# A change to a kernel

A Trainium2 kernel in raw Bass. Each change is traced through the code before it is run; then its result is given, and at the end why.

## The inputs

From the reference program:

~~~python
kernel_name = 'mk_conv_attn_hybrid_d2_conv_nchw128_340f67'
~~~

The reference program's inputs, by name, type and shape:

~~~text
x: float32 [8, 128, 64, 64]
L0_conv_W_in: float32 [128, 512]
L0_conv_conv_w: float32 [256, 2]
L0_conv_conv_b: float32 [256]
L0_conv_W_x: float32 [256, 40]
L0_conv_W_dt: float32 [8, 256]
L0_conv_b_dt: float32 [256]
L0_conv_A_log: float32 [256, 16]
L0_conv_D: float32 [256]
L0_conv_W_out: float32 [256, 128]
L0_conv_gn_gamma: float32 [128]
L0_conv_gn_beta: float32 [128]
L1_attn_W1: float32 [256, 16]
L1_attn_b1: float32 [16]
L1_attn_w2: float32 [16, 1]
L1_attn_b2: float32 [1]
L1_ffn_gate_w: float32 [64, 128]
L1_ffn_gate_b: float32 [64]
L1_ffn_weight1: float32 [64, 129, 512]
L1_ffn_weight2: float32 [64, 513, 128]
~~~

## The kernel

This version passes the check below. Parts that the changes do not touch are left out, as marked.

~~~python
from contextlib import ExitStack
import concourse.bass as bass
from concourse import mybir
ALU = mybir.AluOpType
ACT = mybir.ActivationFunctionType
AX = mybir.AxisListType
F32 = mybir.dt.float32
C = 128
L = 4096
DI = 256
NS = 16
T = 1024
NCH = L // T
SUP = 2048
NA = 16
NE = 64
# ... lines 17 to 20 left out
NDX = 6
NG32 = DI // 8
# ... lines 23 to 27 left out
class Sem:
    def __init__(self, handle):
        self.h, self.n, self.at = handle, 0, {}
    def tick(self, key, step=1):
# ... lines 32 to 37 stand in the diff
    def wait_ge(self, sem, key):
        value = sem.at[key] if key in sem.at or self.e is not COUNTING else 1
        if self.passed.get(sem, 0) < value:
            self.e.wait_ge(sem.h, value)
            self.passed[sem] = value
# ... lines 43 to 46 left out
    tensor_tensor = tensor_scalar = scalar_tensor_tensor = tensor_tensor_scan = tensor_copy = op
    tensor_reduce = bn_stats = bn_aggr = reciprocal = max = match_replace = memset = affine_select = op
COUNTING = Counting()
# ... lines 50 to 56 stand in the diff
            ("SP", "xl xo go bo xr do eo B C rt rx v0 mvo nl to xs fs fl xn el t1o xto lgo gl Gx bias W")):
        for _op in _ops.split():
            ENGINE[_op] = _engine
    TOOK = {"x2": 0.7, "z2": 0.62, "d3": 1.1, "l1": 4.7, "q": 1.16, "t2a": 0.65, "G1a": 3.8, "avv": 0.72, "dnv": 0.75,
# ... lines 61 to 63 left out
            "e3v": 1.65, "e4a": 0.72, "e4v": 0.77, "G0": 4.6, "G1": 2.5, "G1b": 4.4, "G1c": 4.4, "G1d": 4.7,
            "G3v": 0.72, "G4": 0.5, "x1": 2.1, "z1": 1.05, "d1": 2.1, "d2": 1.05, "y": 2.1, "mo": 2.1, "g2": 0.3,
# ... lines 66 to 71 stand in the diff
    RANK = {"S": 0, "ex": 0, "F": 0, "avv": 0, "dnv": 0, "q": 1, "av": 1, "dn": 1, "y": 2, "T": 5, "T4": 5,
            "rt": 0, "rx": 0, "B": 0, "C": 0, "e0": 1, "e0v": 1, "e1": 1, "e1v": 1, "x3": 2, "z3": 2, "d1v": 2,
            "d2v": 2, "d2n": 2, "d4": 2, "k1": 2}
    LAND, STORE, LOAD, SEM = 9.5, 3.0, 4.0, 0.15
    def __init__(self, NB):
        self.NB = NB
        self.order, self.bank, self.uses = [], {}, [0] * 8
        self.misc, self.closer, self.sums = [5, 6, 7], {}, 0
        self.slot, self.slot_before, self.users, self.ring = {}, {}, [None] * NTH, 0
        self.half, self.half_before = [None, None], {}
        self.ex_before, self.ex_user = {}, [None, None]
        self.e_before, self.last_e = {}, [None, None, None]
        self.xn_use, self.xn_last = {}, []
        self.needs, self.ends, self.clock = {}, {}, dict.fromkeys(("ACT", "DVE", "PE", "SP"), 0.0)
        self.bank4 = None
        names = ["T", "F", "S", "ex", "av", "avv", "convl", "x1", "conv", "gate", "low", "soft", "out", "rt", "rx", "BC", "q",
                 "scan", "y", "v", "vl", "norm", "nl", "pro0", "pro1", "fl", "xn", "el", "ea", "eb", "side", "gl", "Gx", "W"]
        self.streams = {n: [] for n in names}
        for b in range(NB):
            for g in range(NCH):
                self.project(b, g)
            self.scan(b)
            self.norm(b)
        for b in range(NB):
            for I in (1, 0):
                self.attention(b, I)
                self.epilogue(b, I)
        for a in range(NB // 2):
            self.gate(a)
        self.add("W", "bias", after=[("e1v", NB - 1, 0, 3)])
        for gi in range(NW):
            self.add("W", "W", gi, after=[("Gx", NB // 2 - 1, 0), ("dn", NB - 1, 0, 7)])
        self.run()
        self.tail()
    def add(self, stream, op, *k, after=()):
        st = (op, *k)
        assert st not in self.needs, st
        self.needs[st] = [x if isinstance(x[1], (int, float)) and isinstance(x[0], tuple) else (x, self.SEM)
# ... lines 110 to 115 stand in the diff
        add, last = self.add, 2 * g + 1
        n = NCH * NG32
        gone, normed = [], b - 2 if b >= 2 and g == 0 else 0 if b == 1 and g == 1 else -1
        if normed >= 0:
            gone = [(op, normed, kk) for kk in T0_ORDER[6:] for op in ("p4g", "p4f")] + [
# ... lines 121 to 126 left out
        for s in (2 * g, 2 * g + 1):
# ... lines 128 to 148 left out
            add("low", "d1", b, s, after=[("x3", b, s, 1)])
            add("low", "d1v", b, s, after=[("d1", b, s)] + (
                [("d2", *prev, 1), (("bo", *prev), self.STORE)] if has else []))
            two = (b, s - 2) if s > 1 else (b - 1, s + 6)
# ... lines 153 to 163 stand in the diff
        add("soft", "k1", b, last, after=[("l1", b, g)])
        add("soft", "do", b, last, after=[("k1", b, last)])
        add("soft", "eo", b, last, after=[("k1", b, last)])
# ... lines 167 to 174 left out
        add, n = self.add, NCH * NG32
# ... lines 176 to 216 left out
        add, NB = self.add, self.NB
# ... lines 218 to 251 left out
        add = self.add
# ... lines 253 to 281 left out
        add, m2 = self.add, jb % 2
# ... lines 283 to 292 left out
        pair, before = jb // 2, (b - 1, 0) if I else (b, 1)
        lo = max(0, (jb - 1) * 128 - I * SUP)
        wait = 1.4 if (jb - 1) * 128 >= I * SUP else 0.2
# ... lines 296 to 307 left out
        add, n = self.add, 8 * (I + 1) - 1
# ... lines 309 to 331 left out
        add = lambda *x, **k: self.add("side", *x, **k)
# ... lines 333 to 350 left out
        self.bank[key] = (i, self.uses[i])
        self.uses[i] += 1
    def bank_for(self, st):
# ... lines 354 to 357 left out
        found = [self.emptied(i) for i in self.misc]
        found = [f for f in found if f]
        return min(found, key=lambda f: f[1]) if found else None
    def emptied(self, i):
# ... lines 362 to 365 left out
    def run(self):
        heads = {n: 0 for n in self.streams}
        left = sum(len(x) for x in self.streams.values())
        while left:
            found = {}
            for name, todo in self.streams.items():
                if heads[name] == len(todo):
                    continue
                st = todo[heads[name]]
                at = 0.0
                for dep, late in self.needs[st]:
                    if dep not in self.ends:
                        break
                    at = max(at, self.ends[dep] + late)
                else:
                    if st[0] in self.EMPTIES or st[0] == "y":
                        bank = self.bank_for(st)
# ... lines 383 to 389 stand in the diff
            engine = min(start, key=lambda e: start[e])
            able = [f for f in found[engine] if f[0] <= start[engine] + 0.01]
            _, _, name, st = min(able, key=lambda f: (f[1], f[0]))
# ... lines 393 to 396 left out
    def put(self, st, start):
# ... lines 398 to 401 left out
        if op in self.EMPTIES:
            i, _ = self.bank_for(st)
# ... lines 404 to 414 left out
    def took(self, op, *k):
        if op in ("T", "T4", "F", "S", "ex"):
            _, I, jb = k[:3]
            w = SUP - max(0, jb * 128 - I * SUP)
            return {"T": 0.19 + 0.000833 * w, "T4": 0.2 + 0.00333 * w, "F": 0.84 + 0.0021 * w, "S": 0.1 + 0.00205 * w,
                    "ex": 0.22 + 0.000833 * w}[op]
# ... lines 421 to 426 stand in the diff
    def slots(self, key, w):
        if w > 1024:
# ... lines 429 to 440 left out
    def tail(self):
        NB = self.NB
# ... lines 443 to 467 left out
def hybrid_kernel(nc, NB, x, W_in, conv_w, conv_b, W_x, W_dt, b_dt, A_log, D, W_out, gn_gamma, gn_beta,
                  W1, b1, w2, b2, gate_w, gate_b, we1, we2, out):
    ctx = ExitStack()
    with ctx:
        def sb(name, shape, dt=F32):
            return ctx.enter_context(nc.sbuf_tensor(name, shape, dt))
        TR = ctx.enter_context(nc.psum_tensor("banks", [128, 8, 512], F32))
        def dram(name, shape):
            return nc.dram_tensor(name, shape, F32, kind="Internal").ap()
# ... lines 477 to 484 left out
        ident = sb("ident", [128, 128])
# ... lines 486 to 489 left out
        Wx = sb("Wx", [128, 2, 40])
        Wdt = sb("Wdt", [128, DI])
        Wo = sb("Wo", [128, 4, C])
        sel = sb("sel", [128, 4, 32])
        W1f = sb("W1f", [128, 8, NA])
        W1g = sb("W1g", [128, 8, NA])
        w2b = sb("w2b", [128, 4, 32])
        gw = sb("gw", [128, NE])
        gmask = sb("gmask", [128, 4])
        rmask = sb("rmask", [128, 8])
        cb = sb("cb", [128, 2])
        cbh = sb("cbh", [128, 2])
        bdt = sb("bdt", [128, 2])
        Dv = sb("Dv", [128, 4])
        An = sb("An", [128, NG32])
        gam = sb("gam", [128, 2])
        b1r = sb("b1r", [128, 1])
        w2r = sb("w2r", [128, 1])
# ... lines 508 to 513 stand in the diff
            a = top[0]
            top[0] += n
            assert top[0] <= ARENA, top[0]
# ... lines 517 to 520 left out
        DXR = [cut(T) for _ in range(NDX)]
# ... lines 522 to 526 left out
        BC = cut(512)
        shared = top[0]
        TZ, XC = halves(cut(T)), halves(cut(T))
        EV, MV2 = cut(2 * T), cut(2 * T)
        E8, MB = ([halves(v[:, T * e:T * e + T]) for e in range(2)] for v in (EV, MV2))
# ... lines 532 to 538 left out
        TH = [cut(SUP) for _ in range(NTH)]
# ... lines 540 to 544 left out
        EPa = [cut(512) for _ in range(2)]
        EPb, EPd = cut(512), cut(512)
        ST = cut(NG32)
# ... lines 548 to 556 left out
        wxl = TH[3][:, 0:2 * 40].rearrange("p (k n) -> p k n", k=2)
        w1l = TH[4][:, 0:2 * NA].rearrange("p (k n) -> p k n", k=2)
        al = TH[5][:, 0:NG32]
# ... lines 560 to 566 left out
        PT = arena[:, 18432:18432 + NE * NB].rearrange("p (e b) -> p e b", b=NB)
# ... lines 568 to 580 left out
        plan = Plan(NB)
        ORDER, BANK = plan.order, plan.bank
# ... lines 583 to 591 stand in the diff
            S(n) for n in ("pad_ve", "x_in", "xc_out", "gt_out", "bc_out", "xr_in"))
        dt_out, dx_out, b_in, mo_out, mo_in, t0x_in, t0_out, xn_out, f_out, xn_in, t0l_in, t1_out = (
            several(n) for n in ("dt_out", "dx_out", "b_in", "mo_out", "mo_in", "t0x_in", "t0_out", "xn_out", "f_out",
                                 "xn_in", "t0l_in", "t1_out"))
        dt_in, dx_in, f_in = several("dt_in", NDT), several("dx_in", NDX), several("f_in", 8)
        c_in, yg_in, x2_out, lg_out = (S(n) for n in ("c_in", "yg_in", "x2_out", "lg_out"))
        tanh, score, exped, masked, filled_th = (S(n) for n in ("tanh", "score", "exped", "masked", "th_filled"))
        xth, zth, soft_ac, ln_ac, decay, t0_ac = (S(n) for n in ("xth", "zth", "soft_ac", "ln_ac", "decay", "t0_ac"))
# ... lines 600 to 605 stand in the diff
            S("lgl_in"), [S("xt_in0"), S("xt_in1")], S("top_ve"), S("gexp_ac"))
        bias_in, w_in, gelu_ac, oe_ve = (
            S("bias_in"), [S(f"w_in{i}") for i in range(NW)], S("gelu_ac"), S("oe_ve"))
# ... lines 609 to 627 left out
        def group(w):
            u, gg = w // 8, PERM[w % 8]
            return w // NG32, 8 * (u % 4) + gg, gg
        def dt_slot(b, w):
            return (b * NCH * NG32 + w) % NDT
        def dx_slot(b, w):
            return (b * NCH * NG32 + w) % NDX
# ... lines 635 to 645 left out
        def written(q_, *key):
            i, u = BANK[key]
            q_.wait_ge(filled[i], u + 1)
        def evacuated(q_, *key):
            i, u = BANK[key]
            q_.wait_ge(emptied[i], u + 1)
        def piece_before(b, t, back):
            return (b, t - back) if t >= back else (b - 1, t - back + 8)
        def shared_left(q_, b):
            if b + 1 < NB:
                s = 2 * plan.early(b + 1) - 1
                for x in (s - 1, s):
                    q_.wait_ge(dt_out[x % 2], (b + 1, x))
                    q_.wait_ge(dx_out[x % 2], (b + 1, x))
# ... lines 660 to 668 left out
        def tensor(e):
            q_ = Waits(e)
            def opened(key):
                i, u = BANK[key]
# ... lines 673 to 683 stand in the diff
                    t = e.transpose(TR[:, i, 128 * j:128 * j + 128], src[j], ident[:, :])
                t.then_inc(f.h, f.tick(u))
            for op, *k in ORDER:
# ... lines 687 to 695 left out
                elif op == "z1":
                    b, t, h = k
                    i, f, u = opened((op, *k))
# ... lines 699 to 704 stand in the diff
                    e.matmul(TR[0:40, i, :], Wx[:, 0, :], XC[:, 0, :], start=True, stop=False)
                    e.matmul(TR[0:40, i, :], Wx[:, 1, :], XC[:, 1, :], start=False, stop=True).then_inc(f.h, f.tick(u))
                elif op == "d2":
                    b, t, h = k
                    evacuated(q_, "d1", b, t)
                    i, f, u = opened((op, *k))
                    e.matmul(TR[:, i, :], Wdt[32:40, h * 128:h * 128 + 128], BC[32:40, :], start=True,
# ... lines 712 to 717 stand in the diff
                        for w in (2 * p, 2 * p + 1):
                            _, _, gg = group(w)
# ... lines 720 to 863 left out
                elif op in ("H", "O"):
# ... lines 865 to 881 left out
                    if go >= 0:
# ... lines 883 to 894 left out
                        e.transpose(TR[:, i, 0:128], OR, ident[:, :]).then_inc(f.h, f.tick(u))
# ... lines 896 to 901 left out
                elif op == "oe":
# ... lines 903 to 905 left out
                    e.transpose(TR[:, i, 0:128], acc[:, 2 * a * NE:2 * a * NE + 2 * NE],
                                ident[:, :]).then_inc(f.h, f.tick(u))
                elif op == "fo":
# ... lines 909 to 911 left out
                    for c in range(8):
                        i, f, u = opened(("fo", b, c))
                        e.matmul(TR[:, i, :], OE[lo:lo + NE, 128 * (b // 2):128 * (b // 2) + 128],
                                 MTs[b // 2][lo:lo + NE, chunk(c)], start=True, stop=True).then_inc(f.h, f.tick(u))
        def vector(e):
            q_ = Waits(e)
            def full(key):
# ... lines 919 to 952 stand in the diff
                    v = e.bn_stats(B4[n][:, j, :], TR[:, i, 128 * j:128 * j + 128])
                v.then_inc(bn_ve.h, bn_ve.tick((*key, "s")))
# ... lines 955 to 958 left out
            def normed(key, n, dst):
# ... lines 960 to 964 left out
                v.then_inc(emptied[i].h, emptied[i].tick(u + 1))
            for op, *k in ORDER:
                if op == "x0":
                    b = k[0]
                    if b:
                        written(q_, "z1", b - 1, 7, 1)
                    e.memset(XS[:, 0:1], 0.0).then_inc(pad_ve.h, pad_ve.tick(b))
# ... lines 972 to 980 stand in the diff
                elif op == "z3":
                    b, t, h = k
                    i, f, u = full(("z1", *k))
# ... lines 984 to 989 stand in the diff
                    if t or b:
                        q_.wait_ge(bc_out, piece_before(b, t, 1))
                    e.tensor_copy(BC[0:40, :], TR[0:40, i, :]).then_inc(f.h, f.tick(u))
                elif op == "d2v":
                    b, t, h = k
                    i, f, u = full(("d2", *k))
                    if t > 1 or b:
                        q_.wait_ge(dt_out[t % 2], piece_before(b, t, 2))
# ... lines 998 to 1001 left out
                elif op == "d2n":
                    b, t = k
                    s = t % 2
                    if t > 1 or b:
                        q_.wait_ge(dx_out[s], piece_before(b, t, 2))
                    for h in range(2):
                        evacuated(q_, "d2", *k, h)
                    e.tensor_scalar(MB[s], E8[s], 0.0, None, ALU.max).then_inc(soft_ve.h, soft_ve.tick((*k, "max")))
                    q_.wait_ge(soft_ve, (*k, "max"))
                    e.scalar_tensor_tensor(out=E8[s], in0=MB[s], scalar=-2.0, in1=E8[s], op0=ALU.mult,
                                           op1=ALU.add).then_inc(soft_ve.h, soft_ve.tick((*k, "neg")))
# ... lines 1013 to 1023 stand in the diff
                elif op == "k1":
                    b, t = k
                    s = t % 2
                    q_.wait_ge(ln_ac, (b, t // 2))
                    e.tensor_tensor(E8[s], E8[s], MB[s], ALU.add).then_inc(dt_ve.h, dt_ve.tick((*k, "dt")))
# ... lines 1029 to 1031 left out
                    e.tensor_tensor(MB[s], XC if s else TZ, E8[s], ALU.mult).then_inc(dt_ve.h, dt_ve.tick(tuple(k)))
                elif op == "u":
                    b, w = k
                    c, _, _ = group(w)
# ... lines 1036 to 1038 left out
                    e.tensor_tensor(DXR[x], DXR[x], BR[c % 2], ALU.mult).then_inc(u_ve.h, u_ve.tick(tuple(k)))
                elif op == "h":
                    b, w = k
                    c, g, _ = group(w)
                    x = dx_slot(b, w)
# ... lines 1044 to 1050 stand in the diff
                    b, w = k
                    _, g, _ = group(w)
                    q_.wait_ge(scan_ve, tuple(k))
                    e.tensor_copy(ST[:, g:g + 1], DXR[dx_slot(b, w)][:, T - 1:T]).then_inc(st_ve.h,
                                                                                         st_ve.tick(tuple(k)))
                elif op == "c":
                    b, w = k
                    c, _, _ = group(w)
# ... lines 1059 to 1065 stand in the diff
                    b, n = k
                    i, f, u = full(("y", *k))
                    kb = n % 4
                    q_.wait_ge(yg_in, (*k, "gate"))
                    e.scalar_tensor_tensor(out=YZ[kb], in0=YZ[kb], scalar=Dv[:, kb:kb + 1], in1=TR[:, i, :],
                                           op0=ALU.mult, op1=ALU.add).then_inc(f.h, f.tick(u))
                    q_.wait_ge(f, u)
                    e.tensor_tensor(YZ[kb], YZ[kb], GT, ALU.mult).then_inc(gate_ve.h, gate_ve.tick(tuple(k)))
# ... lines 1074 to 1335 left out
                elif op == "fo":
# ... lines 1337 to 1339 left out
                    for c in range(8):
                        i, f, u = full(("fo", b, c))
                        e.tensor_tensor(t_[:, chunk(c)], t_[:, chunk(c)], TR[:, i, :],
# ... lines 1343 to 1351 stand in the diff
                    if t % 2 == 0 and h == 0:
                        norm_left(q_, b, t // 2)
                    if t or b:
                        before = piece_before(b, t, 1)
                        written(q_, "d1", *before)
                        q_.wait_ge(xc_out, before)
# ... lines 1358 to 1365 stand in the diff
                        q_.wait_ge(soft_ve, (b, t - 1))
                    elif t or b:
                        q_.wait_ge(dt_ve, piece_before(b, t, 2))
                    written(q_, "z1", *k)
                    e.activation(TZ[:, h, :], TR[:, BANK[("z1", *k)][0], :], ACT.Tanh,
# ... lines 1371 to 1378 stand in the diff
                    e.activation(EV, EV, ACT.Ln, bias=1.0).then_inc(ln_ac.h, ln_ac.tick((b, g)))
                elif op == "q":
# ... lines 1381 to 1386 stand in the diff
                elif op == "t2a":
                    b, n = k
# ... lines 1389 to 1392 left out
                    e.activation(TT[s], M[s], ACT.Tanh, scale=0.5).then_inc(t0_ac.h, t0_ac.tick((b, n)))
                elif op == "T":
# ... lines 1395 to 1404 left out
                    e.activation(TH[plan.slot[key][q]][:, lo:SUP], Fq[:, I * SUP + lo:I * SUP + SUP], ACT.Tanh,
                                 bias=gcol(b, jb, 4 * q + m)).then_inc(tanh.h, tanh.tick(tuple(k)))
                elif op == "T4":
                    b, I, jb, m = k
                    cs, _ = cols(b, I, jb)
# ... lines 1410 to 1412 left out
                    e.activation(t4[:, :, 0:w], t4[:, :, 0:w], ACT.Tanh).then_inc(tanh.h, tanh.tick((*k, 0)))
                elif op == "ex":
# ... lines 1415 to 1421 left out
                    e.activation(EX[jb % 2][:, cs:SUP], S4[:, cs - sh:SUP - sh], ACT.Exp,
                                 bias=b2r[:, 0:1]).then_inc(exped.h, exped.tick(tuple(k)))
                elif op == "G1a":
                    a = k[0]
                    q_.wait_ge(top_ve, (a, "neg"))
                    e.activation(MTs[a], LG, ACT.Exp, bias=T8[:, 9:10],
                                 accum_out=T8[:, 10:11]).then_inc(gexp_ac.h, gexp_ac.tick(a))
                elif op == "H":
                    gi = k[0]
                    i, u = BANK[("ht", gi)]
                    q_.wait_ge(emptied[i], u + 1)
# ... lines 1433 to 1436 left out
        def gpsimd(e):
            q_ = Waits(e)
            def step(ins, name):
                ins.then_inc(po_const.h, po_const.tick(name))
                q_.wait_ge(po_const, name)
            step(e.memset(ident[:, :], 0.0), 0)
            step(e.affine_select(out=ident[:, :], in_=ident[:, :], compare_op=ALU.not_equal, fill=1.0, base=0,
                                 pattern=[[-1, 128]], channel_multiplier=1), 1)
            e.memset(gmask[:], 1.0 / 32)
# ... lines 1446 to 1451 stand in the diff
            step(e.affine_select(out=gmask[:, :], in_=gmask[:, :], compare_op=ALU.is_ge, fill=0.0, base=31,
                                 pattern=[[32, 4]], channel_multiplier=-1), 8)
            step(e.affine_select(out=pick[:, :], in_=pick[:, :], compare_op=ALU.is_equal, fill=0.0, base=-96,
# ... lines 1455 to 1459 left out
            for op, *k in ORDER:
# ... lines 1461 to 1472 left out
                elif op == "ex":
                    b, I, jb = k
                    cs, diag = cols(b, I, jb)
                    if diag:
                        q_.wait_ge(exped, tuple(k))
                        e.affine_select(out=EX[jb % 2][:, cs:cs + 128], in_=EX[jb % 2][:, cs:cs + 128],
                                        compare_op=ALU.is_gt, fill=0.0, base=0, pattern=[[1, 128]],
# ... lines 1480 to 1490 stand in the diff
                (gam[:, 0:1], gn_gamma.rearrange("(p a) -> p a", a=1)),
# ... lines 1492 to 1504 stand in the diff
                    if t or b:
                        written(q_, "z1", *piece_before(b, t, 1), 1)
# ... lines 1507 to 1512 stand in the diff
                    e.dma_start(rows3(xcd[k[0]], k[1]), XC).then_inc(xc_out.h, xc_out.tick(tuple(k), 16))
                elif op == "go":
                    for h in range(2):
                        evacuated(q_, "z1", *k, h)
                    e.dma_start(rows3(gtd[k[0]], k[1]), TZ).then_inc(gt_out.h, gt_out.tick(tuple(k), 16))
                elif op == "bo":
                    evacuated(q_, "d1", *k)
                    e.dma_start(bcd[k[0]][:, chunk(k[1])], BC[0:2 * NS, :]).then_inc(bc_out.h,
                                                                                   bc_out.tick(tuple(k), 16))
                elif op == "xr":
                    b, g = k
                    q_.wait_ge(xc_out, (b, 2 * g))
                    q_.wait_ge(soft_ve, (b, 2 * g + 1))
                    e.dma_start(TZ, rows3(xcd[b], 2 * g)).then_inc(xr_in.h, xr_in.tick((b, g), 16))
                elif op == "do":
                    b, t = k
                    q_.wait_ge(dt_ve, (b, t, "dt"))
                    e.dma_start(rows3(dtd[b], t), E8[t % 2]).then_inc(dt_out[t % 2].h,
                                                                     dt_out[t % 2].tick((b, t), 16))
                elif op == "eo":
                    b, t = k
                    q_.wait_ge(dt_ve, (b, t))
                    e.dma_start(rows3(dxd[b], t), MB[t % 2]).then_inc(dx_out[t % 2].h,
                                                                     dx_out[t % 2].tick((b, t), 16))
                elif op == "B":
                    b, c = k
                    q_.wait_ge(bc_out, (b, 2 * c + 1))
# ... lines 1540 to 1542 left out
                    e.dma_start(BR[c % 2], bcd[b][0:NS, T * c:T * c + T].unsqueeze(1).to_broadcast(
                        [NS, 8, T])).then_inc(b_in[c % 2].h, b_in[c % 2].tick((b, c), 16))
# ... lines 1545 to 1735 left out
        ctx.enter_context(nc.allow_non_contiguous_dma(reason="small constants, strided rows"))
# ... lines 1737 to 1746 left out
def kernel(**inputs):
# ... lines 1748 to 1753 left out
    for name in _INS:
        a = _np.ascontiguousarray(inputs[name])
        arrays[f"in_{name}_dram"] = a
        args.append(nc.dram_tensor(f"in_{name}_dram", a.shape, _mybir.dt.from_np(a.dtype), kind="ExternalInput").ap())
# ... lines 1758 to 1762 left out
~~~

## The check

Each version is built for the chip and then run in the instruction-level simulator with its race detector on. The run must end, and the outputs must be finite and agree with the reference within bounds. A version can fail by a data race, a semaphore race, a deadlock, NaN or inf, wrong values, a read of memory that it has not written, or a refusal by the build. The simulator fills memory that was never written with NaN and refuses most reads of bytes that still belong to an earlier tile. The race detector takes semaphore waits and drains, with what follows from them, as order. Queue order serves between TensorE's matmuls and transposes, except in the row-tile case below; on another engine it does not order a compute instruction's write after an earlier compute instruction's read, whatever the distance. It also counts as data races, when nothing orders them, two engines on one PSUM bank and 32-partition quadrant, reads included; two matmuls from different row tiles of one tiling mode into one bank and quadrant; and two Pool instructions in which different Q7 cores both read or both write the same 16 partitions, the cores being counted from each operand's start partition. A wait on an engine's compute instruction covers its earlier compute instructions. Most reads of SBUF or PSUM bytes last written under another tensor's name are refused, padding included.

## Change 1, to the kernel above

~~~diff
--- before.py
+++ after.py
@@ -32,6 +32,17 @@
         self.n += step
         assert self.at.setdefault(key, self.n) == self.n, key
         return step
+class Each(dict):
+    def __missing__(self, key):
+        return key
+    def __contains__(self, key):
+        return True
+class Uses(Sem):
+    def __init__(self, handle):
+        super().__init__(handle)
+        self.at = Each()
+    def tick(self, key, step=1):
+        return step
 class Waits:
     def __init__(self, e):
         self.e, self.passed = e, {}
@@ -50,7 +61,7 @@
 class Plan:
     ENGINE = {}
     for _engine, _ops in (
-            ("ACT", "T T4 ex x2 z2 d3 l1 q t2a G1a"),
+            ("ACT", "T T4 ex x2 z2 d3 d4a l1 q t2a G1a"),
             ("DVE", "F avv dnv x0 x3 z3 d1v d2v d2n d4 k1 u h c k v1 mov g1 g2v t1 t2 p1v p2v p3v p4g p4f e0v "
                     "e1v e2v e3v e4a e4v G0 G1 G1b G1c G1d G3v G4"),
             ("PE", "S av dn x1 z1 d1 d2 y mo g2 p1 p2 p3g p3f e0 e1 e2 e3 e4 G2 G3"),
@@ -66,6 +77,7 @@
             "p1": 1.1, "p2": 1.1, "p3g": 1.05, "p3f": 1.05, "e0": 2.5, "e1": 1.1, "e2": 1.1, "e3": 1.1, "e4": 1.05,
             "G2": 1.1, "G3": 2.5, "dn": 2.3, "v0": 2.4, "nl": 1.2, "Gx": 1.2, "bias": 1.2, "W": 1.2}
     ISSUE = 0.6
+    LIGHT = {"x2": 1.4, "x3": 0.75, "d1v": 0.65, "d2v": 1.3, "d4a": 2.3, "d4": 2.2, "k": 0.25}
     EMPTIES = {"x1": "x3", "z1": "z3", "d1": "d1v", "d2": "d2v", "mo": "mov", "g2": "g2v", "p1": "p2v", "p2": "p3v",
                "p3g": "p4g", "p3f": "p4f", "e0": "e0v", "e1": "e1v", "e2": "e3v", "e3": "e4a", "e4": "e4v",
                "G2": "G3v", "G3": "G4"}
@@ -110,6 +122,13 @@
                           for x in after]
         self.streams[stream].append(st)
         return st
+    def light(self, b, s):
+        return b == 0 or b == 1 and s < 2 * self.early(1)
+    def engine(self, st):
+        op, k = st[0], st[1:]
+        if op in ("d1v", "d2v") and self.light(*k[:2]) or op == "k" and k[0] == 0:
+            return "ACT"
+        return self.ENGINE[op]
     def early(self, b):
         return 0 if b == 0 else 1 if b == 1 else NCH
     def project(self, b, g):
@@ -153,11 +172,16 @@
             for h in range(2):
                 add("low", "d2", b, s, h, after=[("d1v", b, s)])
                 add("low", "d2v", b, s, h, after=[("d2", b, s, h)] + (
-                    [(("do", *two), self.STORE)] if two[0] >= 0 else []) + (gone if s % 2 == 0 else []))
-            add("low", "d2n", b, s, after=[("d2v", b, s, 1)] + (
-                [(("eo", *two), self.STORE)] if two[0] >= 0 else []))
-            add("low", "d3", b, s, after=[("d2n", b, s)])
-            add("low", "d4", b, s, after=[("d3", b, s), (("go", b, s), self.STORE)])
+                    [((op, *two), self.STORE) for op in ("do", "eo")] if two[0] >= 0 else []) + (gone if s % 2 == 0 else []))
+            if self.light(b, s):
+                add("low", "d3", b, s, after=[("d2v", b, s, 1)])
+                add("low", "d4a", b, s, after=[("d3", b, s), (("go", b, s), self.STORE)])
+                add("low", "d4", b, s, after=[("d4a", b, s)])
+            else:
+                add("low", "d2n", b, s, after=[("d2v", b, s, 1)] + (
+                    [(("eo", *two), self.STORE)] if two[0] >= 0 else []))
+                add("low", "d3", b, s, after=[("d2n", b, s)])
+                add("low", "d4", b, s, after=[("d3", b, s), (("go", b, s), self.STORE)])
             add("out", "bo", b, s, after=[("d1v", b, s)])
         add("soft", "xr", b, g, after=[("d4", b, last), (("xo", b, last - 1), self.STORE)])
         add("soft", "l1", b, g, after=[("d4", b, last)])
@@ -383,7 +407,7 @@
                         if bank is None:
                             continue
                         at = max(at, bank[1])
-                    found.setdefault(self.ENGINE[st[0]], []).append((at, self.RANK.get(st[0], 3), name, st))
+                    found.setdefault(self.engine(st), []).append((at, self.RANK.get(st[0], 3), name, st))
             assert found, [(todo[heads[n]], [d for d, _ in self.needs[todo[heads[n]]] if d not in self.ends])
                            for n, todo in self.streams.items() if heads[n] < len(todo)]
             start = {e: max(self.clock[e], min(f[0] for f in c)) for e, c in found.items()}
@@ -421,6 +445,8 @@
         if op == "av":
             lo = max(0, 256 * k[2] - k[1] * SUP)
             return 2.1 if lo <= 512 * k[3] else 1.2
+        if op in self.LIGHT and (k[0] == 0 if op == "k" else self.light(*k[:2])):
+            return self.LIGHT[op]
         return self.TOOK.get(op, self.ISSUE)
     def shifted(self, jb, cs):
         return SUP - cs <= 1024 and jb % 2 == 0
@@ -508,6 +534,7 @@
         b2r = sb("b2r", [128, 1])
         gb = sb("gb", [128, 1])
         mhalf = sb("mhalf", [128, 4])
+        neg1 = sb("neg1", [128, 1])
         arena = sb("arena", [128, ARENA])
         top = [0]
         def cut(n):
@@ -583,9 +610,9 @@
         def S(name):
             return Sem(ctx.enter_context(nc.semaphore(name)))
         filled = [S(f"bank{i}_filled") for i in range(8)]
-        emptied = [S(f"bank{i}_emptied") for i in range(8)]
-        const_in, po_const, ve_const, ac_const, pe_const = (
-            S(n) for n in ("const_in", "po_const", "ve_const", "ac_const", "pe_const"))
+        emptied = [Uses(ctx.enter_context(nc.semaphore(f"bank{i}_emptied"))) for i in range(8)]
+        const_in, early_in, po_const, ve_const, ac_const, pe_const = (
+            S(n) for n in ("const_in", "early_in", "po_const", "ve_const", "ac_const", "pe_const"))
         def several(name, n=2):
             return [S(f"{name}{i}") for i in range(n)]
         pad_ve, x_in, xc_out, gt_out, bc_out, xr_in = (
@@ -600,6 +627,7 @@
         tx_ve, soft_ve, dt_ve, u_ve, scan_ve, st_ve, cu_ve, gate_ve, mo_ve, gn_ve, t0_ve, f_ve = (
             S(n) for n in ("tx_ve", "soft_ve", "dt_ve", "u_ve", "scan_ve", "st_ve", "cu_ve", "gate_ve", "mo_ve",
                            "gn_ve", "t0_ve", "f_ve"))
+        st_ac = S("st_ac")
         gn_po, ln_po, y_mm, t0_mm, t1_mm = (S(n) for n in ("gn_po", "ln_po", "y_mm", "t0_mm", "t1_mm"))
         bn_ve, g_ve, rd_ve, t1_ve = (S(n) for n in ("bn_ve", "g_ve", "rd_ve", "t1_ve"))
         lgl_in, xt_in, top_ve, gexp_ac = (
@@ -673,11 +701,7 @@
                 if u:
                     q_.wait_ge(emptied[i], u)
                 return i, filled[i], u + 1
-            q_.wait_ge(const_in, "all")
-            q_.wait_ge(po_const, "all")
             q_.wait_ge(ve_const, "early")
-            e.transpose(TR[:, 7, 0:NE], EPa[0][0:NE, 0:C], ident[0:NE, 0:NE]).then_inc(pe_const.h, pe_const.tick("gw"))
-            q_.wait_ge(ve_const, "all")
             def turn4(key, src):
                 i, f, u = opened(key)
                 for j in range(4):
@@ -699,6 +723,11 @@
                     e.matmul(TR[:, i, :], WinS[:, h * 128:h * 128 + 128], XS[:, 1:513], start=True,
                              stop=True).then_inc(f.h, f.tick(u))
                 elif op == "d1":
+                    if k == [0, 1]:
+                        q_.wait_ge(const_in, "all")
+                        q_.wait_ge(po_const, "all")
+                        e.transpose(TR[:, 4, 0:NE], EPa[0][0:NE, 0:C], ident[0:NE, 0:NE]).then_inc(
+                            pe_const.h, pe_const.tick("gw"))
                     i, f, u = opened((op, *k))
                     for h in range(2):
                         evacuated(q_, "x1", *k, h)
@@ -712,6 +741,7 @@
                              stop=True).then_inc(f.h, f.tick(u))
                 elif op == "y":
                     b, p = k
+                    q_.wait_ge(ve_const, "all")
                     i, f, u = opened(("y", b, p // 4)) if p % 4 == 0 else (5, filled[5], BANK[("y", b, p // 4)][1] + 1)
                     q_.wait_ge(cu_ve, (b, 2 * p + 1))
                     for half in range(2):
@@ -919,34 +949,36 @@
                 i, u = BANK[key]
                 q_.wait_ge(filled[i], u + 1)
                 return i, emptied[i], u + 1
-            q_.wait_ge(const_in, "all")
+            for j in range(4):
+                e.memset(TR[:, 2 * j:2 * j + 2, :], 0.0)
+            q_.wait_ge(early_in, "all")
             e.tensor_copy(WinS[:, :], wil[:, DI:2 * DI])
             cw2 = cwrow.rearrange("p (d k) -> p k d", k=2)
             for j in range(2):
                 e.tensor_tensor(Wc[:, j, :], wil[:, 0:DI], cw2[:, j, :], ALU.mult)
+            e.tensor_scalar(cbh[:, :], cb[:, :], 0.5, None, ALU.mult)
             e.tensor_scalar(Wx[:, :, 0:16], wxl[:, :, 8:24], 0.25, None, ALU.mult)
             e.tensor_scalar(Wx[:, :, 16:32], wxl[:, :, 24:40], 0.5, None, ALU.mult)
-            e.tensor_scalar(Wx[:, :, 32:40], wxl[:, :, 0:8], 0.5, None, ALU.mult)
-            e.tensor_scalar(Dv[:, :], Dv[:, :], 0.5, None, ALU.mult)
-            e.tensor_scalar(Wo[:, :, :], Wo[:, :, :], 0.5, None, ALU.mult)
-            e.memset(sel[:, :, :], 0.0).then_inc(ve_const.h, ve_const.tick("sel"))
-            e.tensor_scalar(cbh[:, :], cb[:, :], 0.5, None, ALU.mult)
-            e.tensor_copy(W1f[:, :, :], w1l[:, 0:1, :].to_broadcast([128, 8, NA]))
-            e.memset(w2b[:, :, :], 0.0).then_inc(ve_const.h, ve_const.tick("w2b"))
-            e.tensor_copy(W1g[:, :, :], w1l[:, 1:2, :].to_broadcast([128, 8, NA]))
-            q_.wait_ge(po_const, "all")
-            q_.wait_ge(ve_const, "w2b")
-            for m in range(4):
-                e.tensor_reduce(sel[:, m, 8 * m:8 * m + 8], ident[:, :].rearrange("p (n c) -> p c n", c=8), AX.X,
-                                ALU.add)
-                e.tensor_scalar(w2b[:, m, 8 * m:8 * m + 8], rmask[:, :], w2r[:, 0:1], None, ALU.mult)
-            for j in range(4):
-                z = e.memset(TR[:, 2 * j:2 * j + 2, :], 0.0)
-            z.then_inc(ve_const.h, ve_const.tick("early"))
-            q_.wait_ge(ac_const, "al")
-            e.tensor_scalar(An[:, :], al, -1.0, None, ALU.mult)
-            q_.wait_ge(pe_const, "gw")
-            e.tensor_copy(gw[:, :], TR[:, 7, 0:NE]).then_inc(ve_const.h, ve_const.tick("all"))
+            e.tensor_scalar(Wx[:, :, 32:40], wxl[:, :, 0:8], 0.5, None, ALU.mult).then_inc(ve_const.h,
+                                                                                          ve_const.tick("early"))
+            def later_constants():
+                q_.wait_ge(const_in, "all")
+                q_.wait_ge(po_const, "all")
+                e.tensor_scalar(Dv[:, :], Dv[:, :], 0.5, None, ALU.mult)
+                e.tensor_scalar(Wo[:, :, :], Wo[:, :, :], 0.5, None, ALU.mult)
+                e.memset(sel[:, :, :], 0.0)
+                e.tensor_copy(W1f[:, :, :], w1l[:, 0:1, :].to_broadcast([128, 8, NA]))
+                e.memset(w2b[:, :, :], 0.0).then_inc(ve_const.h, ve_const.tick("w2b"))
+                e.tensor_copy(W1g[:, :, :], w1l[:, 1:2, :].to_broadcast([128, 8, NA]))
+                q_.wait_ge(ve_const, "w2b")
+                for m in range(4):
+                    e.tensor_reduce(sel[:, m, 8 * m:8 * m + 8], ident[:, :].rearrange("p (n c) -> p c n", c=8), AX.X,
+                                    ALU.add)
+                    e.tensor_scalar(w2b[:, m, 8 * m:8 * m + 8], rmask[:, :], w2r[:, 0:1], None, ALU.mult)
+                q_.wait_ge(ac_const, "al")
+                e.tensor_scalar(An[:, :], al, -1.0, None, ALU.mult)
+                q_.wait_ge(pe_const, "gw")
+                e.tensor_copy(gw[:, :], TR[:, 4, 0:NE]).then_inc(ve_const.h, ve_const.tick("all"))
             def stats(key, n):
                 i, f, u = full(key)
                 for j in range(4):
@@ -972,9 +1004,10 @@
                 elif op == "x3":
                     b, t, h = k
                     q_.wait_ge(xth, tuple(k))
-                    e.tensor_scalar(XC[:, h, :], XC[:, h, :], 1.0, None, ALU.add).then_inc(tx_ve.h,
-                                                                                          tx_ve.tick(tuple(k)))
-                    q_.wait_ge(tx_ve, tuple(k))
+                    if not plan.light(b, t):
+                        e.tensor_scalar(XC[:, h, :], XC[:, h, :], 1.0, None, ALU.add).then_inc(tx_ve.h,
+                                                                                              tx_ve.tick(tuple(k)))
+                        q_.wait_ge(tx_ve, tuple(k))
                     i, f, u = full(("x1", *k))
                     e.scalar_tensor_tensor(out=XC[:, h, :], in0=TR[:, i, :], scalar=cb[:, h:h + 1], in1=XC[:, h, :],
                                            op0=ALU.add, op1=ALU.mult).then_inc(f.h, f.tick(u))
@@ -984,6 +1017,8 @@
                     q_.wait_ge(zth, tuple(k))
                     e.scalar_tensor_tensor(out=TZ[:, h, :], in0=TZ[:, h, :], scalar=1.0, in1=TR[:, i, :],
                                            op0=ALU.add, op1=ALU.mult).then_inc(f.h, f.tick(u))
+                elif op in ("d1v", "d2v", "k") and plan.engine((op, *k)) == "ACT":
+                    pass
                 elif op == "d1v":
                     b, t = k
                     i, f, u = full(("d1", *k))
@@ -1013,11 +1048,16 @@
                 elif op == "d4":
                     b, t = k
                     s = t % 2
+                    if k == [0, 1]:
+                        later_constants()
                     q_.wait_ge(soft_ac, tuple(k))
-                    q_.wait_ge(gt_out, tuple(k))
-                    e.tensor_scalar(TZ, E8[s], 1.0, -1.0, ALU.add, ALU.add).then_inc(soft_ve.h,
-                                                                                    soft_ve.tick((*k, "one")))
-                    q_.wait_ge(soft_ve, (*k, "one"))
+                    if plan.light(b, t):
+                        q_.wait_ge(soft_ac, (*k, "one"))
+                    else:
+                        q_.wait_ge(gt_out, tuple(k))
+                        e.tensor_scalar(TZ, E8[s], 1.0, -1.0, ALU.add, ALU.add).then_inc(soft_ve.h,
+                                                                                        soft_ve.tick((*k, "one")))
+                        q_.wait_ge(soft_ve, (*k, "one"))
                     e.tensor_tensor(TZ, E8[s], TZ, ALU.subtract).then_inc(soft_ve.h, soft_ve.tick((*k, "rest")))
                     q_.wait_ge(soft_ve, (*k, "rest"))
                     e.tensor_tensor(MB[s], MB[s], TZ, ALU.add).then_inc(soft_ve.h, soft_ve.tick(tuple(k)))
@@ -1044,7 +1084,7 @@
                     q_.wait_ge(u_ve, tuple(k))
                     q_.wait_ge(decay, tuple(k))
                     if c:
-                        q_.wait_ge(st_ve, (b, w - NG32))
+                        q_.wait_ge(st_ve if b else st_ac, (b, w - NG32))
                     e.tensor_tensor_scan(DXR[x], DTR[dt_slot(b, w)], DXR[x], ST[:, g:g + 1] if c else 0.0,
                                          ALU.mult, ALU.add).then_inc(scan_ve.h, scan_ve.tick(tuple(k)))
                 elif op == "k":
@@ -1059,7 +1099,7 @@
                     x = dx_slot(b, w)
                     q_.wait_ge(scan_ve, tuple(k))
                     if c < NCH - 1:
-                        q_.wait_ge(st_ve, tuple(k))
+                        q_.wait_ge(st_ve if b else st_ac, tuple(k))
                     q_.wait_ge(c_in, (b, c))
                     e.tensor_tensor(DXR[x], DXR[x], CR, ALU.mult).then_inc(cu_ve.h, cu_ve.tick(tuple(k)))
                 elif op == "v1":
@@ -1343,9 +1383,6 @@
                                         ALU.add).then_inc(f.h, f.tick(u))
         def scalar(e):
             q_ = Waits(e)
-            q_.wait_ge(const_in, "all")
-            e.activation(al, al, ACT.Exp).then_inc(ac_const.h, ac_const.tick("al"))
-            q_.wait_ge(ve_const, "all")
             for op, *k in ORDER:
                 if op == "x2":
                     b, t, h = k
@@ -1358,8 +1395,45 @@
                         if t % 2 == 0:
                             q_.wait_ge(dt_ve, before)
                     written(q_, "x1", *k)
+                    light = plan.light(b, t)
                     e.activation(XC[:, h, :], TR[:, BANK[("x1", *k)][0], :], ACT.Tanh, bias=cbh[:, h:h + 1],
-                                 scale=0.5).then_inc(xth.h, xth.tick(tuple(k)))
+                                 scale=0.5).then_inc(xth.h, xth.tick((*k, "tanh") if light else tuple(k)))
+                    if light:
+                        q_.wait_ge(xth, (*k, "tanh"))
+                        e.activation(XC[:, h, :], XC[:, h, :], ACT.Identity, bias=1.0).then_inc(xth.h,
+                                                                                               xth.tick(tuple(k)))
+                elif op == "d1v" and plan.light(*k):
+                    b, t = k
+                    written(q_, "d1", *k)
+                    if t or b:
+                        q_.wait_ge(bc_out, piece_before(b, t, 1))
+                    i, u = BANK[("d1", *k)]
+                    e.activation(BC[0:40, :], TR[0:40, i, :], ACT.Identity).then_inc(emptied[i].h,
+                                                                                   emptied[i].tick(u + 1))
+                elif op == "d2v" and plan.light(*k[:2]):
+                    b, t, h = k
+                    s = t % 2
+                    written(q_, "d2", *k)
+                    if t > 1 or b:
+                        q_.wait_ge(dt_out[s], piece_before(b, t, 2))
+                        q_.wait_ge(dx_out[s], piece_before(b, t, 2))
+                    i, u = BANK[("d2", *k)]
+                    e.activation(MB[s][:, h, :], TR[:, i, :], ACT.Relu, bias=bdt[:, h:h + 1])
+                    e.activation(E8[s][:, h, :], TR[:, i, :], ACT.Abs, bias=bdt[:, h:h + 1]).then_inc(
+                        emptied[i].h, emptied[i].tick(u + 1))
+                elif op == "d4a":
+                    b, t = k
+                    q_.wait_ge(soft_ac, tuple(k))
+                    q_.wait_ge(gt_out, tuple(k))
+                    e.activation(TZ, E8[t % 2], ACT.Identity, bias=1.0).then_inc(soft_ac.h, soft_ac.tick((*k, "add")))
+                    q_.wait_ge(soft_ac, (*k, "add"))
+                    e.activation(TZ, TZ, ACT.Identity, bias=neg1[:, 0:1]).then_inc(soft_ac.h, soft_ac.tick((*k, "one")))
+                elif op == "k" and k[0] == 0:
+                    b, w = k
+                    _, g, _ = group(w)
+                    q_.wait_ge(scan_ve, tuple(k))
+                    e.activation(ST[:, g:g + 1], DXR[dx_slot(b, w)][:, T - 1:T], ACT.Identity).then_inc(
+                        st_ac.h, st_ac.tick(tuple(k)))
                 elif op == "z2":
                     b, t, h = k
                     if t % 2:
@@ -1371,8 +1445,17 @@
                                  scale=0.5).then_inc(zth.h, zth.tick(tuple(k)))
                 elif op == "d3":
                     b, t = k
-                    q_.wait_ge(soft_ve, (*k, "neg"))
-                    e.activation(E8[t % 2], E8[t % 2], ACT.Exp).then_inc(soft_ac.h, soft_ac.tick(tuple(k)))
+                    light = plan.light(b, t)
+                    if k == [0, 0]:
+                        q_.wait_ge(const_in, "all")
+                        e.activation(al, al, ACT.Exp).then_inc(ac_const.h, ac_const.tick("al"))
+                    if light:
+                        for h in range(2):
+                            evacuated(q_, "d2", *k, h)
+                    else:
+                        q_.wait_ge(soft_ve, (*k, "neg"))
+                    e.activation(E8[t % 2], E8[t % 2], ACT.Exp, scale=-1.0 if light else 1.0).then_inc(
+                        soft_ac.h, soft_ac.tick(tuple(k)))
                 elif op == "l1":
                     b, g = k
                     q_.wait_ge(soft_ve, (b, 2 * g + 1))
@@ -1381,6 +1464,7 @@
                     b, w = k
                     _, g, _ = group(w)
                     s = dt_slot(b, w)
+                    q_.wait_ge(ve_const, "all")
                     q_.wait_ge(dt_in[s], (b, w))
                     e.activation(DTR[s], DTR[s], ACT.Exp,
                                  scale=An[:, g:g + 1]).then_inc(decay.h, decay.tick(tuple(k)))
@@ -1446,6 +1530,7 @@
             e.memset(rmask[:], 1.0)
             e.memset(ones[:], 1.0)
             e.memset(pick[:], 1.0)
+            e.memset(neg1[:], -1.0)
             step(e.memset(mhalf[:], -0.5), 6)
             step(e.affine_select(out=gmask[:, :], in_=gmask[:, :], compare_op=ALU.is_ge, fill=0.0, base=0,
                                  pattern=[[-32, 4]], channel_multiplier=1), 7)
@@ -1480,11 +1565,12 @@
                                         channel_multiplier=-1).then_inc(masked.h, masked.tick(tuple(k)))
         def sync(e):
             q_ = Waits(e)
-            loads = [
+            early = [
                 (wil, W_in), (cwrow, conv_w.rearrange("d k -> (d k)").partition_broadcast(128)),
                 (cb[:, :], conv_b.rearrange("(h p) -> p h", p=128)),
                 (wxl, W_x.rearrange("(k p) n -> p k n", p=128)), (Wdt[32:40, :], W_dt),
-                (bdt[:, :], b_dt.rearrange("(h p) -> p h", p=128)),
+                (bdt[:, :], b_dt.rearrange("(h p) -> p h", p=128))]
+            loads = [
                 (Dv[0:64, :], D.rearrange("(k p) -> p k", p=64)), (Dv[64:128, :], D.rearrange("(k p) -> p k", p=64)),
                 (Wo[0:64, :, :], W_out.rearrange("(k p) n -> p k n", p=64)),
                 (Wo[64:128, :, :], W_out.rearrange("(k p) n -> p k n", p=64)),
@@ -1492,13 +1578,13 @@
                 (gam[:, 1:2], gn_beta.rearrange("(p a) -> p a", a=1)),
                 (w1l, W1.rearrange("(k p) n -> p k n", p=128)), (b2r[:, :], b2.partition_broadcast(128)),
                 (EPa[0][0:NE, 0:C], gate_w), (gb[0:NE, :], gate_b.rearrange("(p a) -> p a", a=1)),
-                (gb[NE:2 * NE, :], gate_b.rearrange("(p a) -> p a", a=1))]
-            loads.append((b1r[:, :], b1.rearrange("(p a) -> p a", a=1).unsqueeze(0).to_broadcast([8, NA, 1])))
-            loads.append((w2r[:, :], w2.unsqueeze(0).to_broadcast([8, NA, 1])))
+                (gb[NE:2 * NE, :], gate_b.rearrange("(p a) -> p a", a=1)),
+                (b1r[:, :], b1.rearrange("(p a) -> p a", a=1).unsqueeze(0).to_broadcast([8, NA, 1])),
+                (w2r[:, :], w2.unsqueeze(0).to_broadcast([8, NA, 1]))]
             for n in range(NS):
                 loads.append((al[8 * n:8 * n + 8, :], A_log.rearrange("(g c) n -> n c g", c=8)[n]))
-            for n, (dst, src) in enumerate(loads):
-                e.dma_start(dst, src).then_inc(const_in.h, const_in.tick("all" if n == len(loads) - 1 else n, 16))
+            for n, (dst, src) in enumerate(early):
+                e.dma_start(dst, src).then_inc(early_in.h, early_in.tick("all" if n == len(early) - 1 else n, 16))
             for op, *k in ORDER:
                 if op == "xl":
                     b, t = k
@@ -1507,6 +1593,10 @@
                     d = (e.dma_start(XS[:, 0:513], xd[b][:, 512 * t - 1:512 * t + 512]) if t
                          else e.dma_start(XS[:, 1:513], xd[b][:, 0:512]))
                     d.then_inc(x_in.h, x_in.tick((b, t), 16))
+                    if k == [0, 0]:
+                        for n, (dst, src) in enumerate(loads):
+                            e.dma_start(dst, src).then_inc(const_in.h,
+                                                           const_in.tick("all" if n == len(loads) - 1 else n, 16))
                 elif op == "xo":
                     for h in range(2):
                         evacuated(q_, "x1", *k, h)
~~~

### Trace

1. Hunks in order.
 - `Each`/`Uses`: a semaphore whose key is its own value.
 - `ENGINE`, `LIGHT`, `light`, `engine`: for batch 0 and the first pieces of batch 1, `d1v`, `d2v` and a new `d4a` go to ACT. `k` of batch 0 also goes to ACT.
 - `project`: the light branch has no `d2n`; `d4a` is placed between `d3` and `d4`.
 - `run`/`took`: engine and time lookups.
 - `neg1`: a new [128,1] tensor.
 - `emptied` becomes `Uses`; `early_in` and `st_ac` are new.
 - PE: start waits are cut to `ve_const "early"`; the gate-weight transpose moves to `d1` (0,1), bank 4; `y` waits `ve_const "all"`.
 - DVE: constants are split into early ones and `later_constants()`, which is called at `d4` (0,1). `x3`, `d4`, `h` and `c` get light variants.
 - ACT: start waits are removed; light `x2`, `d1v`, `d2v`, `d4a`, `k`, `d3` and the `al` exponential are added; `q` waits `ve_const "all"`.
 - Pool: `e.memset(neg1[:], -1.0)`.
 - SP: six loads on `early_in`; the rest go on `const_in` after `xl` (0,0).

2. Does `Uses` keep the emptied counts right? Every printed increment is `tick(u + 1)`, worth 1, and waits name `u` or `u + 1`. PE opens use u only after `wait_ge(emptied[i], u)`, so the increment for use 1 cannot precede that for use 0, even when one is by ACT and the other by DVE. First use: u=0, no wait, value 1 after. Second: wait 1, value 2 after. The key equals the value, so the order of tracing engines no longer matters. Closed by `return key` with `return step`.

3. Is `ve_const` still ordered? Ticks come early=1, w2b=2, all=3, all by DVE. PE waits 1 at start and 3 at `y`; ACT waits 3 at `q`. The tick "sel" is gone; no printed line waits for it, and left-out PE lines could not be checked for it. The waits on w2b=2 cover the `sel` memset, which stands earlier on the same engine.

4. Early operands. `Wc`, `WinS`, `Wx`, `cbh` read `wil`, `cwrow`, `wxl`, `cb`, all six-load data under `early_in "all"` = 96. `Wdt` and `bdt` are in the same set. ACT's `x2` reads `cbh` after `written(q_, "x1", *k)`, and PE's x1 follows `ve_const "early"`, which follows DVE. The same chain covers `bdt` in `d2v`. The bank memsets precede the instruction with the "early" increment, so PE's first PSUM write is ordered after them.

5. Deadlock through later constants? `later_constants` at `d4` (0,1) waits `const_in "all"`, `po_const "all"`, `ac_const "al"` (ACT `d3` (0,0)) and `pe_const "gw"` (PE `d1` (0,1)). In stream "low" both precede `d4` (0,1). `const_in` is issued after `xl` (0,0), which waits for nothing. `q` and `y` need `ve_const "all"`; if either stood before `d4` (0,1) on its engine it would block, but `q` waits `dt_in`, whose data descend from `do` and `k1` after `d4` (0,1). No cycle.

6. Light `d2v`: ACT writes `MB[s]` with Relu and `E8[s]` with Abs after `dt_out[s]` and `dx_out[s]` of two pieces back. `d3` waits `evacuated(q_, "d2", *k, h)` for both halves, then Exp with scale -1 gives exp(-|x|). `d4` waits `soft_ac` (k,"one"), which is later on ACT than both. MB then gets the remainder as before; the former max and -2·max+x path made the same max(x,0) and -|x|. Values agree.

7. `d4a` writes TZ: `gt_out` for this piece covers the store's read and, through it, `z3`'s write. `soft_ac "add"` separates its two instructions. The bias of the second is `neg1[:, 0:1]`, a [P,1] SBUF pointer, legal for ScalarE. Who orders the write of those bytes before this read?

8. The writer is Pool: `e.memset(neg1[:], -1.0)`, followed by `step(e.memset(mhalf[:], -0.5), 6)`, so the first to announce it is `po_const`. Who waits on `po_const` before the first `d4a`, (0,0)? The old ACT start had `q_.wait_ge(ve_const, "all")`, and DVE had reached that through `po_const "all"`; both are removed from the start. The remaining printed waits on `po_const`: PE at `d1` when `k == [0, 1]`, and DVE in `later_constants` at `d4` (0,1).

9. Does either precede `d4a` (0,0)? Stream "low" is taken by its head, and in `project` the pieces run `for s in (2 * g, 2 * g + 1)`. Piece 0 puts `d1`, `d1v`, `d2`, `d2v`, `d3`, `d4a`, `d4`; only then comes `d1` (0,1). So PE's `po_const` wait is after `d4a` (0,0) in ORDER, and nothing ACT waits for there lies behind it.

10. The chain into `d4a` (0,0), walked back: `soft_ac` (0,0) from ACT's `d3`, which waits `const_in "all"` and the d2 evacuations by ACT. `const_in` comes from SP's DMAs after `xl` (0,0), whose printed waits apply only `if t or b`. `gt_out` (0,0) comes from SP after `evacuated(q_, "z1", 0, 0, h)` by DVE, whose waits are `zth` and bank fills. PE's fills follow `ve_const "early"`, and DVE's early part waits only `early_in "all"`, from SP. `x2` waits x1's fill; `norm_left` at b=0 is left out, but piece 0 has no earlier norm to wait on. No link leads to Pool. The new light `x2` uses `bias=1.0`, the same constant form as `l1`, so it hides no Pool wait in printed lines.

11. So `neg1` is written by Pool and read by ACT at `d4a` (0,0) with no semaphore between. In time the memset is probably far ahead, so values would likely be right, but the Trainium skill's big-picture page says engines synchronise only through semaphores, and the detector counts only waits and drains.

12. Remaining places. `k` on ACT for b=0: `st_ac` is waited by `h` (c>0) and `c`; ST writes for batch 1 by DVE follow DVE's batch-0 scans, which waited `st_ac`. Bank 4 for the gate transpose: bank choice is left out, so its earlier use before `d1` (0,1) cannot be decided here.

13. Weighing: the unordered read of `neg1` exists on every schedule and is met at the first `d4a`; the bank 4 question is only possible. No deadlock, value or operand fault was found. The forecast is a data race between Pool's memset of `neg1` and ACT's second `d4a` instruction of piece (0,0).

Verdict before the run: it fails with a data race (chance of passing: 12 in 100).

### Result

The version failed with a data race.

~~~text
RaceCondition: Single-core race (core 0)
READ(neg1) without proper synchronization with prior op WRITE(neg1) which is Pool instruction #12, but this READ is only synchronized with Pool instructions through #4.
Prior Instruction I-66747 :  PL Memset out=[dt.float32@neg1_set:[[1, 128], [1, 1]]] mode=Const constant=3212836864 
Current Instruction I-56165 : ACT Activation wait:S[soft_ac]>=2 out=[dt.float32@arena_set+16900:[[54552, 128], [1, 1024]]] in=[dt.float32@arena_set+16900:[[54552, 128], [1, 1024]], dt.float32@neg1_set:[[1, 128], [1, 1]], 1, 0] func=ActivationFunctionType.Identity  update:S[soft_ac]++1
~~~

## Trying a fix

Steps 7 to 11 found this fault: the WRITE of `neg1`, Pool instruction #12 (I-66747), is unordered before the READ in ACT's I-56165, which waits `soft_ac` for 2 and is synchronized with Pool only through #4. ACT needs `po_const "all"` before `d4a` reads the bias.

~~~diff
--- before.py
+++ after.py
@@ -1424,4 +1424,5 @@
                 elif op == "d4a":
                     b, t = k
+                    q_.wait_ge(po_const, "all")
                     q_.wait_ge(soft_ac, tuple(k))
                     q_.wait_ge(gt_out, tuple(k))
~~~

The `po_const "all"` wait covers the earlier Pool memset of `neg1`, so the bias read is ordered, and `Waits` passes the repeated waits. No deadlock is expected: DVE and PE used the same count at their starts in the passing version. The remaining risk is a second race behind this one, most likely over bank 4, whose assignment is left out, or over constants now loaded later. Neither is visible in the printed lines, so a pass is likelier. Chance of passing: 80 in 100.

The patched version passed the check.

The run confirms that the `po_const "all"` wait closes the race and that neither a deadlock nor a second race follows in the simulator; the patched version was not run on a chip. The patch is a real semaphore edge, so it cures the fault. It asks slightly more than needed: the increment of step 6 would already cover the memset, while "all" also covers Pool steps 7 and 8 and what follows them, and the wait stands before the first `d4a` activation, which does not read `neg1`. The forecast's doubts over bank 4 and over constants now loaded later rested on left-out lines.

## Why change 1 failed

A read on one engine of bytes that another engine wrote needs a chain of waits or drains from the write; the check and the message set that rule, and the Trainium skill's big-picture page calls unsynced access a real hazard. Before the change, ACT's starting `q_.wait_ge(ve_const, "all")` carried Pool's constants through DVE. On a chip the memset would probably land long before the read, but nothing ensures it (not run).

The trace in hindsight. Steps 8, 9 and 11 decided it and hold: the writer, the two late waits, and the missing order between them and the first `d4a`.

Three slips. Step 2's "Every printed increment is `tick(u + 1)`" is wrong in form: many of DVE's are written `f.tick(u)`, where `full` has already returned `u + 1`. The values are the same, so its conclusion stands. Step 8's "The remaining printed waits on `po_const`: PE at `d1`" and DVE leaves out Pool's own `q_.wait_ge(po_const, name)` in `step`; those order nothing on ACT, so the finding stands. Step 10's "No link leads to Pool" is too strong: the message has the read synchronized with Pool through #4, by a link that the printed lines do not show. That link ends before #12, so it does not cover the memset. The sums hold: six early loads make 96, and the `ve_const` values are 1, 2 and 3.

Step 12's bank 4 doubt rested on left-out lines, as did step 3's on "sel"; the patched version keeps both and passed, which settles them for the check only. The run showed no second fault.

To carry over. When a change adds a read of bytes that another engine writes, or moves or removes a wait on which such a read may rest, walk back from the read and find the chain of waits or drains that reaches the write.
